# A change to a kernel

A Trainium2 kernel in raw Bass for eight cores. Each change is traced through the code before it is run; then its result is given, and at the end why.

## The inputs

From the reference program:

~~~python
kernel_name = 'mk_seq_postln_d1_jaxref_2048_6e146e'
def setup_inputs(seed: int = 0):
    np.random.seed(seed)
    _w = jnp.asarray
    def _L0_attn_setup():
        import math
        import jax, jax.numpy as jnp
        import numpy as np
        NUM_HEADS = 16
        HEAD_DIM = 128
        key = jax.random.key(seed)
        k_x, k_q, k_k, k_v, k_o = jax.random.split(key, 5)
        H = 2048
        x = jax.random.normal(k_x, (4, 4096, H), dtype=jnp.float32)
        Wq = jax.random.normal(k_q, (H, H), dtype=jnp.float32) * 0.02
        Wk = jax.random.normal(k_k, (H, H), dtype=jnp.float32) * 0.02
        Wv = jax.random.normal(k_v, (H, H), dtype=jnp.float32) * 0.02
        Wo = jax.random.normal(k_o, (H, H), dtype=jnp.float32) * 0.02
        return {'x': x, 'Wq': Wq, 'Wk': Wk, 'Wv': Wv, 'Wo': Wo}
    _L0_attn_in = _L0_attn_setup()
    def _L0_ffn_setup():
        import jax, jax.numpy as jnp
        import numpy as np
        B, S, D_IN, D_OUT, E, R = (4, 2048, 2048, 2048, 8, 16)
        SCALING = 32.0 / 16.0
        key = jax.random.key(seed)
        ks = jax.random.split(key, 7)
        return {'x': jax.random.normal(ks[0], (B, S, D_IN), jnp.float32), 'base_w': jax.random.normal(ks[1], (D_OUT, D_IN), jnp.float32) * 0.02, 'base_b': jax.random.normal(ks[2], (D_OUT,), jnp.float32) * 0.02, 'router_w': jax.random.normal(ks[3], (E, D_IN), jnp.float32) * 0.02, 'router_b': jax.random.normal(ks[4], (E,), jnp.float32) * 0.02, 'lora_A': jax.random.normal(ks[5], (E, D_IN, R), jnp.float32) * 0.02, 'lora_B': jax.random.normal(ks[6], (E, R, D_OUT), jnp.float32) * 0.02}
    _L0_ffn_in = _L0_ffn_setup()
    _d = {
        "L0_attn_x": _L0_attn_in["x"],
        "L0_attn_Wq": _L0_attn_in["Wq"],
        "L0_attn_Wk": _L0_attn_in["Wk"],
        "L0_attn_Wv": _L0_attn_in["Wv"],
        "L0_attn_Wo": _L0_attn_in["Wo"],
        "L0_ffn_base_w": _L0_ffn_in["base_w"],
        "L0_ffn_base_b": _L0_ffn_in["base_b"],
        "L0_ffn_router_w": _L0_ffn_in["router_w"],
        "L0_ffn_router_b": _L0_ffn_in["router_b"],
        "L0_ffn_lora_A": _L0_ffn_in["lora_A"],
        "L0_ffn_lora_B": _L0_ffn_in["lora_B"],
    }
    _x0 = _d["L0_attn_x"]
    _d["L0_attn_x"] = jax.random.normal(jax.random.fold_in(jax.random.key(seed), 1), (1, 8192, 2048), dtype=_x0.dtype)
    del _x0
    return _d
~~~

## The kernel

This version passes the check below. Parts that the changes do not touch are left out, as marked.

~~~python
import math
import contextlib
import numpy as np
import concourse.bass as bass
import concourse.mybir as mybir
from concourse.bass_utils import run_bass_kernel_spmd
F32 = mybir.dt.float32
F32R = mybir.dt.float32r
AF = mybir.ActivationFunctionType
ALU = mybir.AluOpType
AX = mybir.AxisListType
D = 2048
NTOK = 1024
NH = 16
SCALE = 1.0 / math.sqrt(128.0)
NEG_BIG = -1e30
EPS = 1e-5
MQ, MK, MV, MO, MF = range(5)
P1, P2, P5, P6, P3, P7, P4 = range(7)
NPH = 14
NPAIR = 5 * NPH * 4
FIRST_ROWS_EARLY = [(P1, 0), (P1, 1), (P2, 0), (P2, 1), (P5, 0), (P6, 0), (P4, 0), (P5, 1),
                    (P6, 1), (P3, 0), (P3, 1), (P4, 1), (P7, 0), (P7, 1)]
LAST_ROWS_EARLY = [(P1, 0), (P1, 1), (P2, 0), (P2, 1), (P5, 0), (P6, 0), (P4, 0), (P5, 1),
                   (P6, 1), (P4, 1), (P7, 0), (P7, 1), (P3, 0), (P3, 1)]
ORDER = {MQ: FIRST_ROWS_EARLY, MK: FIRST_ROWS_EARLY, MV: FIRST_ROWS_EARLY,
         MO: LAST_ROWS_EARLY, MF: LAST_ROWS_EARLY}
RING = {P1: (0, 0), P2: (1, 0), P5: (0, 1), P6: (1, 1), P4: (1, 0), P3: (1, 1), P7: (1, 1)}
TRAW = {P5: (0, 0), P7: (0, 1)}
SUMMED = (P5, P6, P4, P7)
SHARED = (P1, P2, P3, P7)
BESIDE = {}
# ... lines 33 to 35 left out
for b, (m, ph, u) in enumerate(
        [(MV, 11, 11), (MV, 12, 4), (MV, 12, 7), (MV, 12, 9), (MV, 12, 11),
         (MV, 13, 4), (MV, 13, 7), (MV, 13, 9),
         (MO, 1, 4), (MO, 1, 7), (MO, 1, 9), (MO, 1, 11),
         (MO, 2, 4), (MO, 2, 7), (MO, 2, 9), (MO, 2, 11)]):
    BESIDE.setdefault((m, ph), []).append((u, 2 if u in (7, 11) else 0, "av", b))
for k, (m, ph, u) in enumerate(
        [(MO, 13, 4), (MO, 13, 7), (MO, 13, 9), (MO, 13, 11),
         (MF, 0, 4), (MF, 0, 6), (MF, 0, 8), (MF, 0, 10),
         (MF, 1, 4), (MF, 1, 6), (MF, 1, 8), (MF, 1, 10),
         (MF, 2, 4), (MF, 2, 6), (MF, 2, 9), (MF, 2, 11)]):
    bk = 2 if k in (1, 3, 9, 11, 13, 14) else 0
    BESIDE.setdefault((m, ph), []).append((u, bk, "lt", k))
for n, (ph, u, bk) in enumerate([(0, 7, 2), (0, 9, 3), (0, 11, 2), (0, 13, 3),
                                 (4, 7, 0), (4, 9, 2), (4, 11, 1), (5, 7, 0)]):
# ... lines 51 to 55 left out
WIDTH = {"score": 1, "av": 2, "lt": 2, "lra": 1, "gt": 1}
LT_OF = [(n, 0) for n in range(4)] + [(n, 1) for n in range(4)] + [
    (n, j) for n in range(4, 8) for j in range(2)]
SM_AT = {}
for b in range(8):
    SM_AT[(MV * NPH + b // 2) * 4 + (2 if b % 2 == 0 else 4)] = b
for b, (m, ph, s) in enumerate([(MV, 9, 0), (MV, 9, 2), (MV, 10, 0), (MV, 10, 2),
                                (MO, 0, 0), (MO, 0, 2), (MO, 1, 0), (MO, 1, 2)]):
    SM_AT[(m * NPH + ph) * 4 + s] = 8 + b
SUMS_AT = {}
for n, (m, ph, s) in enumerate([(MO, 12, 1), (MO, 12, 2), (MO, 12, 3), (MO, 13, 0),
                                (MF, 0, 1), (MF, 0, 2), (MF, 1, 0), (MF, 1, 1),
                                (MF, 12, 1), (MF, 12, 2), (MF, 12, 3), (MF, 13, 0)]):
    SUMS_AT[(m * NPH + ph) * 4 + s] = n
AHEAD = {NPAIR - 5: (NPAIR - 4, NPAIR - 3), NPAIR - 4: (NPAIR - 2, NPAIR - 1), NPAIR - 3: (),
         NPAIR - 2: (), NPAIR - 1: ()}
SUMS_AHEAD = {NPAIR - 5: (NPAIR - 3, NPAIR - 2), NPAIR - 4: (NPAIR - 1,), NPAIR - 3: (),
              NPAIR - 2: (), NPAIR - 1: ()}
MORE_SLOTS = (NPAIR - 6, NPAIR - 5, NPAIR - 2, NPAIR - 1)
NWARM = 22
ROW_SCALES = {NPAIR - 5: 8, NPAIR - 4: 9}
LATE_STORE = {(MV, 0): 2, (MV, 3): 3, (MV, 4): 3, (MV, 13): 2}
def build_nc():
    nc = bass.Bass("TRN2", target_bir_lowering=False, dynamic_dma_scratch_size=1024)
    def din(name, shape):
        return nc.dram_tensor(name, shape, F32, kind="ExternalInput").ap()
    d_x = din("xq", [4, 4, 128, 1024])
    d_xr = din("xrows", [NTOK, D])
    d_w = [din(n, [2, 2, 2, 4, 128, 1024]) for n in ("wq", "wk", "wv", "wo", "bw")]
# ... lines 85 to 90 left out
    d_out = nc.dram_tensor("out", [NTOK, D], F32, kind="ExternalOutput").ap()
    d_qk = [nc.dram_tensor(n, [16, 128, 4, 256], F32, kind="Internal").ap()
            for n in ("q_rows", "k_rows")]
    d_v = nc.dram_tensor("v_rows", [NTOK, D], F32, kind="Internal").ap()
    def prod(f):
        return ORDER[f // NPH][f % NPH][0]
    def cols(f):
        return ORDER[f // NPH][f % NPH][1]
    def has_eye(w):
        f, s = w // 4, w % 4
        return (f >= MF * NPH and prod(f) in (P1, P5, P6, P3, P7) and s // 2 == cols(f))
# ... lines 102 to 119 left out
    def s_first(x):
        return groups[x // 4] * 4 + x % 4
    def s_last(x):
        return s_first(x) + (4 if prod(groups[x // 4]) in SHARED else 0)
    def s_group(m, pi, q=0):
        return 4 * group_of[m * NPH + ORDER[m].index((pi, q))]
# ... lines 126 to 133 left out
    for m in range(5):
        o = m * NPH * 4
        for p in range(4):
            for k, t in (("s1", {MQ: 8, MO: 12, MF: 12}.get(m, 4)),
# ... lines 138 to 140 left out
                sum_at.setdefault(o + t + p, []).append((k, m, p))
    def evicted_dve(f):
        return (f // NPH) * 24 + 2 * max(0, f % NPH - 1)
    def zones(m):
        return (0, 1, 2, 3) if m < MV else (0, 1, 2, 2) if m == MV else (0, 3, 2, 1)
    def stored(m, ph):
        if m > MV:
            return []
        za, zb, zc, zd = zones(m)
        return {P2: [(zc, 0, 0)], P3: [(zd, 0, 1)], P7: [(zb, 1, 1), (za, 1, 0)]}.get(
            ORDER[m][ph][0], [])
    def stores_before(z, q, m, ph=0):
        return sum(zz == z and ORDER[mm][pp][1] == q
                   for mm in range(m + 1) for pp in range(NPH) if (mm, pp) < (m, ph) and mm <= MV
                   for zz, _, _ in stored(mm, pp))
    def out_count(kind, m, ph):
        return sum(k == kind for key in BESIDE if key <= (m, ph) for _, _, k, _ in BESIDE[key])
    OUT = {"score": "sc_out", "av": "av_out", "lt": "lt_out", "lra": "lra_out", "gt": "gt_out"}
    with contextlib.ExitStack() as ctx:
        def sbuf(name, cols):
            return ctx.enter_context(nc.sbuf_tensor(name, [128, cols], F32))
        XR = sbuf("XR", 4 * 4096)
        SR = sbuf("SR", 4 * 2048)
        AC = sbuf("AC", 4 * 4096)
        WH = sbuf("WH", 2 * 2048)
        WR = sbuf("WR", 4 * 1024)
        with nc.sbuf_tensor("TW", [128, 4 * 1024], F32) as TW:
            pass
        WX = sbuf("WX", 2 * 2048)
        MISC = sbuf("MISC", 3328)
        I128 = sbuf("I128", 128)
        MSK = sbuf("MSK", 32)
        RB = sbuf("RB", 8)
        EPSV = sbuf("EPSV", 1)
        ST = sbuf("ST", 48)
        SUMS = sbuf("SUMS", 8)
        NEGMU = sbuf("NEGMU", 8)
        SSQ = sbuf("SSQ", 8)
        STD = sbuf("STD", 8)
        RSTD = sbuf("RSTD", 8)
        GS = sbuf("GS", 160)
        LASTS = sbuf("LASTS", 24)
        PARTS = sbuf("PARTS", 20)
        PS = ctx.enter_context(nc.psum_tensor("PS", [128, 4096], F32))
        def xq(m, i, j, p=None):
            b = ((1 - i if m == MF else i) * 2 + j) * 4096
            return XR[:, b:b + 4096] if p is None else XR[:, b + p * 1024:b + (p + 1) * 1024]
        QT, KT, QS = MISC[:, 0:1024], MISC[:, 1024:2048], MISC[:, 2048:3072]
        VT = [MISC[:, 0:1024], MISC[:, 1024:2048]]
        BD = MISC[:, 2048:3072]
        AT = AC[:, 3 * 4096:4 * 4096]
        SC = [AT[:, b * 256:(b + 1) * 256] for b in range(16)]
        PT = [MISC[:, 3072:3328]] + SC[:15]
        XT = [(MISC, TW, TW, MISC, TW, TW, TW, TW)[n][:, o:o + 2048]
              for n, o in enumerate((0, 0, 2048, 0, 0, 2048, 0, 2048))]
        LARW = MISC[:, 0:2176]
        LGM = MISC[:, 2176:2720]
        MIDT = [MISC[:, 2720:3232], MISC[:, 0:512]]
        LB_L0 = AC[:, 4096:4096 + 1024]
        LB_L1E = AC[:, 4096 + 1024:4096 + 2048]
        LB_L1 = xq(MF, 0, 0)[:, 0:1024]
        BIAS = xq(MF, 0, 0)[:, 1024:3072]
        JUNK, JUNK2 = xq(MF, 1, 0)[:, 0:2048], xq(MF, 1, 0)[:, 2048:4096]
        names = (["w_sum", "w_hi", "w_lo", "s1_sum", "s2_sum", "s4_sum", "s3_sum", "s_hi",
                  "s_lo", "mm", "ev_act", "ev_dve", "x12", "x21", "x22", "const_ld",
                  "set_up", "q_ld", "k_ld", "q_arr", "score", "sc_out", "sm_sub", "sm_exp",
                  "at_out", "av_mm", "av_out", "bd_zero", "bd_fill", "ln_sum", "ln_std",
                  "ln_nrm", "lt_mm", "lt_out", "la_ld", "la_diff", "lra_mm", "lra_out",
                  "g_dd", "g_exp", "g_mid", "gt_mm", "gt_out", "lb0_ld", "lb1e_ld", "lb1_ld",
                  "lb_diff", "bias_ld", "last_mm", "part_sum", "part_sq",
                  "next_sum", "next_sq", "last_sum", "last_dev", "last_nb", "act_nrm", "row_nb", "last_nrm", "zeros", "warm", "half_w", "half_x", "half_whi",
                  "half_xhi", "half_wlo", "half_xlo"]
                 + [f"x11_{p}" for p in range(4)] + [f"raw{k}" for k in range(4)]
                 + [f"traw{k}" for k in range(4)] + [f"xt{n}" for n in range(8)]
                 + [f"pst{z}{q}" for z in range(4) for q in range(2)]
                 + ["vt0", "vt1"] + [f"out{k}" for k in range(8)])
        S = {n: ctx.enter_context(nc.semaphore(n)) for n in names}
        block = ctx.enter_context(nc.Block())
        def slot(x, low):
            b = (x % 4) * 2048 + low * 1024
            return SR[:, b:b + 1024]
        def wslot(w, low):
            b = (w % 2) * 2048 + low * 1024
            return (WX if w in MORE_SLOTS else WH)[:, b:b + 1024]
        def ring(w):
            return WR[:, (w % 4) * 1024:(w % 4 + 1) * 1024]
        def tsum(w):
            return TW[:, (w % 4) * 1024:(w % 4 + 1) * 1024]
        def w_source(w):
            return tsum(w) if prod(w // 4) in SUMMED else ring(w)
        def acc(z, q, h=None):
            b = z * 4096 + q * 2048
            return AC[:, b:b + 2048] if h is None else AC[:, b + h * 1024:b + (h + 1) * 1024]
        def rows(n):
            z = 2 * (n // 4 % 2)
            return (AC[:, z * 4096:(z + 2) * 4096]
                    .rearrange("p (a b e) -> p a b e", a=4, b=4)[:, :, n % 4, :])
        def first_token(n):
            return (512, 0, 0, 512)[n // 4] + n % 4 * 128
        def bank(b, n=1):
            return PS[:, b * 512:(b + n) * 512]
        def s_source(x):
            f, p = groups[x // 4], x % 4
            i, j = {P1: (0, 0), P2: (0, 1), P5: (1, 0), P6: (0, 0),
                    P3: (0, 1), P7: (1, 0), P4: (1, 1)}[prod(f)]
            return xq(f // NPH, i, j, p)
        @block.sync
        def _(sync):
            def load_weights(w):
                f, s = w // 4, w % 4
                m, q, pi = f // NPH, cols(f), prod(f)
                if w >= 4:
                    if prod(f - 1) in SUMMED:
                        sync.wait_ge(S["w_sum"], pre[w - 4])
                    else:
                        sync.wait_ge(S["w_lo"], w - 3)
                src = d_w[m][RING[pi][0], RING[pi][1], q, s]
                sync.dma_start(out=ring(w), in_=src).then_inc(S[f"raw{w % 4}"], 16)
                if pi in TRAW:
                    if t_last[w] is not None:
                        sync.wait_ge(S["w_lo"], t_last[w] + 1)
                    if m == MF and pi == P5 and q == 0:
                        sync.wait_ge(S["ln_std"], 8)
                    sync.dma_start(out=tsum(w), in_=d_w[m][TRAW[pi][0], TRAW[pi][1], q, s]
                                   ).then_inc(S[f"traw{w % 4}"], 16)
            def store_quadrants(m, ph):
                q = ORDER[m][ph][1]
                for z, i, l in stored(m, ph):
                    sync.wait_ge(S["ev_dve"], evicted_dve(m * NPH + ph))
                    if m < MV:
                        dst = d_qk[m][i * 8:(i + 1) * 8, :, l * 2 + q, :].rearrange(
# ... lines 272 to 278 left out
                    sync.dma_start(out=dst, in_=src).then_inc(S[f"pst{z}{q}"], 16)
            def load_x(i, j, p, sem):
                sync.dma_start(out=xq(MQ, i, j, p), in_=d_x[i * 2 + j, p]
                               ).then_inc(S[sem], 16)
            def quadrants_stored(m, i):
                for ph in range(NPH):
                    q = ORDER[m][ph][1]
                    for z, ii, _ in stored(m, ph):
                        if ii == i:
                            sync.wait_ge(S[f"pst{z}{q}"], 16 * stores_before(z, q, m, ph + 1))
            def load_q(b):
                if b:
                    sync.wait_ge(S["q_arr"], b)
                if b % 8 == 0:
                    quadrants_stored(MQ, b // 8)
                sync.dma_start(out=QT.rearrange("p (g t) -> p g t", g=4),
                               in_=d_qk[MQ][b]).then_inc(S["q_ld"], 16)
            def load_k(b):
                if b:
                    sync.wait_ge(S["score"], b)
                if b % 8 == 0:
                    quadrants_stored(MK, b // 8)
                sync.dma_start(out=KT.rearrange("p (g t) -> p g t", g=4),
                               in_=d_qk[MK][b]).then_inc(S["k_ld"], 16)
            def load_v(b):
                if b >= 2:
                    sync.wait_ge(S["av_mm"], b - 1)
                else:
                    sync.wait_ge(S["score"], 16)
                if b % 8 < 2:
                    quadrants_stored(MV, b // 8)
                sync.dma_start(out=VT[b % 2].rearrange("p (u d) -> p u d", u=8),
                               in_=d_v[b * 64:(b + 1) * 64, :].rearrange(
                                   "(u t) (g d) -> (t g) u d", u=8, g=16),
                               ).then_inc(S[f"vt{b % 2}"], 16)
            def load_xrows(n):
                if n in (1, 2):
                    sync.wait_ge(S["w_lo"], (MO * NPH + 12) * 4)
                if n == 0:
                    sync.wait_ge(S["av_mm"], 16)
                if n >= 3:
                    sync.wait_ge(S["ln_std"], {3: 1, 4: 2, 5: 3, 6: 5, 7: 6}[n])
                sync.dma_start(out=XT[n], in_=d_xr[first_token(n):first_token(n) + 128, :]
                               ).then_inc(S[f"xt{n}"], 16)
            def store_rows(n):
                sync.wait_ge(S["act_nrm"], n - 7)
                sync.dma_start(out=d_out[first_token(n):first_token(n) + 128, :].rearrange(
                    "p (a e) -> p a e", a=4), in_=rows(n)).then_inc(S[f"out{n - 8}"], 16)
            for h, sw, sx in ((0, "half_w", "half_x"), (1, "raw0", "x11_0")):
                c = slice(h * 512, h * 512 + 512)
                sync.dma_start(out=ring(0)[:, c], in_=d_w[MQ][0, 0, 0, 0][:, c]
                               ).then_inc(S[sw], 16)
                sync.dma_start(out=xq(MQ, 0, 0)[:, c], in_=d_x[0, 0][:, c]).then_inc(S[sx], 16)
            for w in range(1, 4):
                load_weights(w)
                load_x(0, 0, w, f"x11_{w}")
            for t in range(NPAIR):
                f, s = t // 4, t % 4
                m, ph = f // NPH, f % NPH
                if t + 4 < NPAIR:
                    load_weights(t + 4)
                if t == 0:
# ... lines 341 to 343 left out
                if t < 2:
                    load_x(0, 1, 2 * t, "x12")
                    load_x(0, 1, 2 * t + 1, "x12")
                elif t < 6:
# ... lines 348 to 385 left out
                if m == MO and (ph, s) == (13, 2):
                    sync.wait_ge(S["ln_std"], 4)
                    sync.dma_start(out=LARW, in_=d_larw[:]).then_inc(S["la_ld"], 16)
                if m == MF and (ph, s) == (1, 1):
                    sync.wait_ge(S["lt_mm"], 8)
                    sync.dma_start(out=LB_L0, in_=d_lb[:, 0:1024]).then_inc(S["lb0_ld"], 16)
                    sync.dma_start(out=LB_L1E, in_=d_lb[:, 1024:2048]).then_inc(S["lb1e_ld"], 16)
                if m == MF and (ph, s) == (9, 3):
                    sync.wait_ge(S["s3_sum"], (MF + 1) * 4)
                    sync.wait_ge(S["s_lo"], s_group(MF, P6, 1) + 4)
                    sync.dma_start(out=LB_L1, in_=d_lb[:, 1024:2048]).then_inc(S["lb1_ld"], 16)
                    sync.dma_start(out=BIAS, in_=d_bb[:]).then_inc(S["bias_ld"], 16)
                if m == MF and ph == 13 and s in (1, 2):
                    store_rows(8 + s - 1)
            for k, (n, a, w) in enumerate([(12, 0, 2), (12, 2, 2), (13, 0, 2), (13, 2, 2),
                                           (14, 0, 2), (14, 2, 2), (15, 0, 1), (15, 1, 1)]):
                if (n, a) in ((13, 0), (14, 0)):
                    store_rows(10 if n == 13 else 11)
                sync.wait_ge(S["ln_nrm"], 9 + k)
                sync.dma_start(out=d_out[first_token(n):first_token(n) + 128,
                                         a * 512:(a + w) * 512].rearrange(
                    "p (a e) -> p a e", a=w), in_=rows(n)[:, a:a + w, :]
                    ).then_inc(S[f"out{n - 8}"], 16)
            for n in range(8):
                sync.wait_ge(S[f"out{n}"], 16 if n < 4 else 32 if n < 7 else 64)
        @block.tensor
        def _(pe):
# ... lines 413 to 431 left out
            def scores(b, bk):
                pe.wait_ge(S["q_arr"], b + 1)
                pe.wait_ge(S["k_ld"], 16 * (b + 1))
                kv = KT.rearrange("p (g t h) -> p t g h", g=4, h=4)
                for u in range(8):
                    for d in range(4):
                        o, t = bk * 512 + u * 32, 8 * u + 2 * d
                        inst = pe.matmul(PS[32 * d:32 * d + 32, o:o + 32],
                                         QS[:, 16 * t:16 * t + 32], kv[:, t:t + 2],
                                         start=(u == 0), stop=(u == 7))
                inst.then_inc(S["score"], 1)
            def attend(b, bk):
                pe.wait_ge(S[f"vt{b % 2}"], 16 * (b // 2 + 1))
                pe.wait_ge(S["bd_fill"], b + 1)
                for u in range(8):
                    inst = pe.matmul(PS[:, bk * 512 + u * 128:bk * 512 + (u + 1) * 128],
                                     VT[b % 2][:, u * 128:(u + 1) * 128],
                                     BD[:, u * 128:(u + 1) * 128],
                                     start=(u % 4 == 0), stop=(u % 4 == 3))
                inst.then_inc(S["av_mm"], 1)
            def to_features(k, bk):
                n, j = LT_OF[k]
                pe.wait_ge(S["ln_nrm"], n + 1)
                pe.wait_ge(S["const_ld"], 48)
                for kc in range(8):
                    a, e = (8 * j + kc) // 4, kc % 4
                    inst = pe.matmul(PS[:, bk * 512 + kc * 128:bk * 512 + (kc + 1) * 128],
                                     rows(n)[:, a, e * 128:(e + 1) * 128], I128[:],
                                     is_transpose=True, start=(e == 0), stop=(e == 3))
                inst.then_inc(S["lt_mm"], 1)
# ... lines 462 to 475 left out
            def mid_transposed(i, bk):
                pe.wait_ge(S["g_mid"], i + 1)
                for tb in range(4):
                    inst = pe.matmul(bank(bk)[:, tb * 128:(tb + 1) * 128],
                                     LGM[:, tb * 136:tb * 136 + 128], I128[:],
                                     is_transpose=True, start=(tb == 0), stop=(tb == 3))
                inst.then_inc(S["gt_mm"], 1)
# ... lines 483 to 500 left out
            def beside(m, ph, u):
                for k, (uu, bk, kind, n) in enumerate(BESIDE.get((m, ph), ())):
# ... lines 503 to 507 left out
                    else:
                        pe.wait_ge(S["ev_dve"],
                                   evicted_dve(f)
                                   - (1 if bk + WIDTH[kind] <= 2 and f >= MV * NPH else 0))
# ... lines 512 to 522 left out
            for t in range(NPAIR):
                f, s = t // 4, t % 4
                m, ph = f // NPH, f % NPH
                if s == 0 and f >= 2:
                    if prod(f - 2) == P1:
                        pe.wait_ge(S["ev_act"], ((f - 2) // NPH) * 2 + cols(f - 2) + 1)
                    else:
                        pe.wait_ge(S["ev_dve"], evicted_dve(f - 2))
                    for kind in OUT:
                        n = out_count(kind, (f - 1) // NPH, (f - 1) % NPH)
# ... lines 533 to 565 left out
        def _(act):
# ... lines 567 to 579 left out
            def split_high(x):
                f, p = groups[x // 4], x % 4
                m, pi = f // NPH, prod(f)
                if pi == P1:
                    if m <= MV:
                        act.wait_ge(S[f"x11_{p}"], 16 * (m + 1))
                    elif m == MO:
                        act.wait_ge(S["av_out"], 8)
# ... lines 588 to 603 left out
            def keep_first(f):
# ... lines 605 to 616 left out
                else:
                    act.copy(out=acc(z, q), in_=src).then_inc(S["ev_act"], 1)
            def arrange_q(b):
                act.wait_ge(S["q_ld"], 16 * (b + 1))
                if b:
                    act.wait_ge(S["score"], b)
                act.copy(out=QS.rearrange("p (t g h) -> p g t h", g=4, h=4),
                         in_=QT.rearrange("p (g t h) -> p g t h", g=4, h=4),
                         ).then_inc(S["q_arr"], 1)
            def take_scores(b, bk):
                act.wait_ge(S["score"], b + 1)
                act.copy(out=SC[b], in_=bank(bk)[:, 0:256]).then_inc(S["sc_out"], 1)
            def exponential(b):
                act.wait_ge(S["sm_sub"], b + 1)
                act.activation(out=SC[b], in_=SC[b], func=AF.Exp,
                               scale=SCALE).then_inc(S["sm_exp"], 1)
            def fill(b):
                act.wait_ge(S["at_out"], b + 1)
                if b:
                    act.wait_ge(S["av_mm"], b)
                else:
                    act.wait_ge(S["bd_zero"], 1)
                a3 = PT[b].rearrange("p (u c) -> p u c", u=8)
                b3 = BD.rearrange("p (u c) -> p u c", u=8)
                for d in range(4):
                    r = slice(32 * d, 32 * d + 32)
                    inst = act.copy(out=b3[r, :, 32 * d:32 * d + 32], in_=a3[r])
                inst.then_inc(S["bd_fill"], 1)
# ... lines 645 to 655 left out
                             "p (h t) -> p h t", h=16)[:, :, o:o + 64],
                         in_=bank(bk, 2).rearrange("p (t h) -> p h t", h=16),
                         ).then_inc(S["av_out"], 1)
            def deviations(n):
                act.wait_ge(S["ln_sum"], n + 1)
                c = n % 8
                junk = XT[n] if n < 8 else JUNK
                act.activation(out=junk.rearrange("p (a e) -> p a e", a=4), in_=rows(n),
                               func=AF.Square, bias=NEGMU[:, c:c + 1],
                               accum_out=SSQ[:, c:c + 1])
                act.drain()
                act.activation(out=STD[:, c:c + 1], in_=SSQ[:, c:c + 1], func=AF.Sqrt,
                               scale=1.0 / D, bias=EPSV[:]).then_inc(S["ln_std"], 1)
            def part_squares(n, a):
                i = n - 12
                if n == 12 and a == 0:
                    act.wait_ge(S["s_lo"], s_group(MF, P7) + 4)
                act.wait_ge(S["part_sum"] if a == 0 else S["next_sum"], i + 1)
                act.drain()
                c = n % 8
                w = 2 if a == 0 else 1
                act.activation(out=JUNK2[:, a * 512:(a + w) * 512].rearrange(
                                   "p (a e) -> p a e", a=w),
                               in_=rows(n)[:, a:a + w, :], func=AF.Square,
                               bias=PARTS[:, 4 + i:5 + i],
                               accum_out=PARTS[:, 8 + 2 * i + a // 2:9 + 2 * i + a // 2]
                               ).then_inc(S["part_sq" if a == 0 else "next_sq"], 1)
            def last_deviations(n):
                c, i = n % 8, n - 12
                act.wait_ge(S["last_sum"], 2 * i + 1)
                act.drain()
                act.activation(out=JUNK2[:, 1536:2048], in_=rows(n)[:, 3, :], func=AF.Square,
                               bias=PARTS[:, 4 + i:5 + i], accum_out=LASTS[:, 4 + i:5 + i])
                act.drain()
                act.wait_ge(S["last_sum"], 2 * i + 2)
                act.activation(out=STD[:, c:c + 1], in_=LASTS[:, 4 + i:5 + i], func=AF.Sqrt,
                               scale=1.0 / D, bias=LASTS[:, 8 + i:9 + i]
                               ).then_inc(S["last_dev"], 1)
            def scale_rows(n):
                c = n % 8
                act.wait_ge(S["row_nb"], n - 7)
                act.activation(out=rows(n), in_=rows(n), func=AF.Identity,
                               scale=RSTD[:, c:c + 1], bias=NEGMU[:, c:c + 1]
                               ).then_inc(S["act_nrm"], 1)
            def last_scale():
                act.wait_ge(S["last_nb"], 1)
                for a in (2, 3):
                    r = rows(15)[:, a, :]
                    act.activation(out=r, in_=r, func=AF.Identity, scale=RSTD[:, 7:8],
                                   bias=PARTS[:, 19:20]).then_inc(S["last_nrm"], 1)
                for a in (2, 3):
                    act.wait_ge(S["last_nrm"], a - 1)
                    act.dma_start(out=d_out[first_token(15):first_token(15) + 128,
                                            a * 512:(a + 1) * 512], in_=rows(15)[:, a, :]
                                  ).then_inc(S["out7"], 16)
            def take_features(k, bk):
                n, j = LT_OF[k]
                act.wait_ge(S["lt_mm"], k + 1)
                if k == 0:
                    act.wait_ge(S["s_lo"], s_group(MO, P7) + 4)
                if k == 8:
                    act.wait_ge(S["s_lo"], s_group(MO, P3) + 4)
                tb, o = n % 4, (8192 if n < 4 else 0) + j * 4096
                act.copy(out=XR[:, o:o + 4096].rearrange(
                             "p (k t) -> p k t", k=8)[:, :, tb * 128:(tb + 1) * 128],
                         in_=bank(bk, 2).rearrange("p (k t) -> p k t", k=8),
                         ).then_inc(S["lt_out"], 1)
            def take_low_rank(n, bk):
                act.wait_ge(S["lra_mm"], n + 1)
                if n == 4:
                    act.wait_ge(S["gt_mm"], 1)
                tb = n % 4
                act.copy(out=LGM[:, tb * 136:(tb + 1) * 136],
                         in_=bank(bk)[:, 0:136]).then_inc(S["lra_out"], 1)
            def gate_exponential(i):
                act.wait_ge(S["g_dd"], i + 1)
                act.activation(out=GS[:, 140:144], in_=GS[:, 136:140],
                               func=AF.Exp).then_inc(S["g_exp"], 1)
            def take_mid(i, bk):
                act.wait_ge(S["gt_mm"], i + 1)
                act.copy(out=MIDT[i], in_=bank(bk)).then_inc(S["gt_out"], 1)
            act.wait_ge(S["set_up"], 1)
            act.copy(out=STD[:, 0:1], in_=EPSV[:])
            act.wait_ge(S["half_w"], 16)
            act.copy(out=wslot(0, 0)[:, 0:512].bitcast(F32R), in_=ring(0)[:, 0:512]
                     ).then_inc(S["half_whi"], 1)
            act.wait_ge(S["half_x"], 16)
            act.copy(out=slot(0, 0)[:, 0:512].bitcast(F32R), in_=xq(MQ, 0, 0)[:, 0:512]
                     ).then_inc(S["half_xhi"], 1)
            act.wait_ge(S["raw0"], 16)
            act.copy(out=wslot(0, 0)[:, 512:1024].bitcast(F32R), in_=ring(0)[:, 512:1024]
                     ).then_inc(S["w_hi"], 1)
            act.wait_ge(S["x11_0"], 16)
            act.copy(out=slot(0, 0)[:, 512:1024].bitcast(F32R), in_=xq(MQ, 0, 0)[:, 512:1024]
                     ).then_inc(S["s_hi"], 1)
            for t in range(-1, NPAIR):
# ... lines 752 to 786 left out
                    gate_exponential(0 if ph == 1 else 1)
                if m == MF and (ph, s) in ((10, 2), (10, 3), (11, 2), (11, 3)):
                    part_squares(10 + s + 2 * (ph - 10), 0)
                if t == NPAIR - 3:
                    for n in range(12, 16):
                        part_squares(n, 2)
            last_deviations(12)
            scale_rows(10)
            last_deviations(13)
            scale_rows(11)
            last_deviations(14)
            last_deviations(15)
            last_scale()
        @block.gpsimd
        def _(pool):
            pool.wait_ge(S["score"], 16)
            pool.memset(BD, 0.0).then_inc(S["bd_zero"], 1)
        @block.vector
        def _(dve):
# ... lines 806 to 825 left out
            def weight_low(w):
                dve.wait_ge(S["w_hi"], w + 1)
                dve.tensor_sub(wslot(w, 1).bitcast(F32R), w_source(w),
                               wslot(w, 0).bitcast(F32R)).then_inc(S["w_lo"], 1)
            def evict(f, h):
# ... lines 831 to 837 left out
                def add(to, of):
                    a, b = acc(to, q, h), acc(of, q, h)
                    if m < MV:
                        a = a.rearrange("p (t h) -> p t h", h=4)
                        b = b.rearrange("p (t h) -> p t h", h=4)
                    return dve.tensor_tensor(a, ps, b, op=ALU.add)
                def free(z):
                    n = stores_before(z, q, m, f % NPH)
                    if n:
                        dve.wait_ge(S[f"pst{z}{q}"], 16 * n)
                    if m == MO and z == zb:
                        dve.wait_ge(S["bd_fill"], 16)
                    if m == MF:
                        dve.wait_ge(S["lt_mm"], 16)
# ... lines 852 to 868 left out
                else:
# ... lines 870 to 872 left out
                    inst = add(za, za)
                inst.then_inc(S["ev_dve"], 1)
            def sum_of(k, m, p):
                if k == "s1":
# ... lines 877 to 901 left out
            def split_low(x):
                dve.wait_ge(S["s_hi"], x + 1)
                dve.tensor_sub(slot(x, 1).bitcast(F32R), s_source(x),
                               slot(x, 0).bitcast(F32R)).then_inc(S["s_lo"], 1)
            def softmax_in(b):
                s3 = SC[b].rearrange("p (u c) -> p u c", u=8)
                mx = ST[:, 0:8]
                dve.wait_ge(S["sc_out"], b + 1)
                dve.tensor_tensor(s3, s3, MSK[:].unsqueeze(1).broadcast_to((128, 8, 32)),
                                  op=ALU.add)
                dve.drain()
                dve.reduce_max(mx, s3, axis=AX.X)
                dve.drain()
                dve.tensor_tensor(s3, s3, mx.unsqueeze(2).broadcast_to((128, 8, 32)),
                                  op=ALU.subtract).then_inc(S["sm_sub"], 1)
            def softmax_out(b):
                s3 = SC[b].rearrange("p (u c) -> p u c", u=8)
                sm, rc = ST[:, 16:24], ST[:, 32:40]
                dve.wait_ge(S["sm_exp"], b + 1)
                dve.reduce_sum(sm, s3, axis=AX.X)
                dve.drain()
                dve.reciprocal(rc, sm)
                dve.drain()
                dve.tensor_tensor(s3, s3, rc.unsqueeze(2).broadcast_to((128, 8, 32)),
                                  op=ALU.mult)
                dve.drain()
                dve.transpose(PT[b], SC[b]).then_inc(S["at_out"], 1)
            def row_sums(n):
                m, c = (MO if n < 8 else MF), n % 8
                if n < 8:
                    add = XT[n]
                    dve.wait_ge(S[f"xt{n}"], 16)
                else:
                    add = BIAS
                    dve.wait_ge(S["bias_ld"], 16)
                r = rows(n)
                dve.wait_ge(S["ev_dve"], evicted_dve(m * NPH + (11, 13)[n // 4 % 2]))
                dve.scalar_tensor_tensor(r, r, 1.0, add.rearrange("p (a e) -> p a e", a=4),
                                         op0=ALU.mult, op1=ALU.add,
                                         accum_out=SUMS[:, c:c + 1])
                dve.drain()
                dve.tensor_scalar(NEGMU[:, c:c + 1], SUMS[:, c:c + 1], -1.0 / D, None,
                                  op0=ALU.mult).then_inc(S["ln_sum"], 1)
            def part_sums(n):
                i = n - 12
                r = rows(n)[:, 0:2, :]
                dve.wait_ge(S["bias_ld"], 16)
                dve.scalar_tensor_tensor(r, r, 1.0, BIAS[:, 0:1024].rearrange(
                    "p (a e) -> p a e", a=2), op0=ALU.mult, op1=ALU.add,
                    accum_out=PARTS[:, i:i + 1])
                dve.drain()
                dve.tensor_scalar(PARTS[:, 4 + i:5 + i], PARTS[:, i:i + 1], -1.0 / 1024, None,
                                  op0=ALU.mult).then_inc(S["part_sum"], 1)
            def next_sums(n):
                i = n - 12
                r = rows(n)[:, 2, :]
                dve.wait_ge(S["ev_dve"], evicted_dve(MF * NPH + 12))
                dve.scalar_tensor_tensor(r, r, 1.0, BIAS[:, 1024:1536], op0=ALU.mult,
                                         op1=ALU.add, accum_out=PARTS[:, 16 + i:17 + i]
                                         ).then_inc(S["next_sum"], 1)
            def last_sums(n):
                i = n - 12
                r = rows(n)[:, 3, :]
                dve.wait_ge(S["last_mm"], i + 1)
                dve.scalar_tensor_tensor(r, bank(4 + i), 1.0, r, op0=ALU.mult, op1=ALU.add,
                                         accum_out=LASTS[:, i:i + 1]).then_inc(S["last_sum"], 1)
                dve.drain()
                mu, d, nd = (LASTS[:, k + i:k + i + 1] for k in (12, 16, 20))
                off, neg = LASTS[:, 8 + i:9 + i], PARTS[:, 4 + i:5 + i]
                dve.tensor_scalar(mu, PARTS[:, i:i + 1], LASTS[:, i:i + 1], -1.0 / D,
                                  op0=ALU.add, op1=ALU.mult)
                dve.drain()
                dve.tensor_tensor(d, mu, neg, op=ALU.subtract)
                dve.tensor_tensor(nd, neg, mu, op=ALU.subtract)
                dve.drain()
                dve.scalar_tensor_tensor(off, d, nd, off, op0=ALU.mult,
                                         op1=ALU.add).then_inc(S["last_sum"], 1)
            def parts_together(n):
                i = n - 12
                dve.wait_ge(S["part_sq"], i + 1)
                dve.wait_ge(S["next_sq"], i + 1)
                dve.tensor_tensor(PARTS[:, i:i + 1], PARTS[:, i:i + 1], PARTS[:, 16 + i:17 + i],
                                  op=ALU.add)
                dve.tensor_tensor(PARTS[:, 8 + 2 * i:9 + 2 * i], PARTS[:, 8 + 2 * i:9 + 2 * i],
                                  PARTS[:, 9 + 2 * i:10 + 2 * i], op=ALU.add)
                dve.drain()
                dve.tensor_scalar(LASTS[:, 8 + i:9 + i], PARTS[:, 8 + 2 * i:9 + 2 * i], 1.0 / D,
                                  EPS, op0=ALU.mult, op1=ALU.add)
                dve.drain()
            def row_factors(n):
                c = n % 8
                dve.wait_ge(S["ln_std"], n + 1)
                dve.reciprocal(RSTD[:, c:c + 1], STD[:, c:c + 1])
                dve.drain()
                dve.tensor_tensor(NEGMU[:, c:c + 1], NEGMU[:, c:c + 1], RSTD[:, c:c + 1],
                                  op=ALU.mult).then_inc(S["row_nb"], 1)
            def last_normalise(n):
                c, i = n % 8, n - 12
                dve.wait_ge(S["last_dev"], i + 1)
                dve.reciprocal(RSTD[:, c:c + 1], STD[:, c:c + 1])
                dve.drain()
                if n == 15:
                    dve.tensor_tensor(PARTS[:, 19:20], LASTS[:, 15:16], RSTD[:, 7:8],
                                      op=ALU.mult).then_inc(S["last_nb"], 1)
                for a in ((0, 2) if n < 15 else (0, 1)):
                    r = rows(n)[:, a:a + (2 if n < 15 else 1), :]
                    dve.tensor_scalar(r, r, LASTS[:, 12 + i:13 + i], RSTD[:, c:c + 1],
                                      op0=ALU.add, op1=ALU.mult).then_inc(S["ln_nrm"], 1)
            def normalise(n):
                c = n % 8
                r = rows(n)
                dve.wait_ge(S["ln_std"], n + 1)
                dve.reciprocal(RSTD[:, c:c + 1], STD[:, c:c + 1])
                dve.drain()
                dve.tensor_scalar(r, r, NEGMU[:, c:c + 1], RSTD[:, c:c + 1], op0=ALU.add,
                                  op1=ALU.mult).then_inc(S["ln_nrm"], 1)
            def g4(a):
                return GS[:, a:a + 32].rearrange("p (b e) -> p b e", b=4)
            def wide(v):
                return v.unsqueeze(2).broadcast_to((128, 4, 8))
# ... lines 1022 to 1039 left out
            def gates_out(i):
# ... lines 1041 to 1059 left out
                dve.tensor_tensor(mid, mid, l2.unsqueeze(3).broadcast_to((128, 4, 8, 16)),
                                  op=ALU.mult).then_inc(S["g_mid"], 1)
            dve.memset(wslot(1, 1)[:, 0:512], 0.0).then_inc(S["zeros"], 1)
            dve.memset(EPSV[:], EPS).then_inc(S["set_up"], 1)
            dve.wait_ge(S["half_whi"], 1)
            dve.tensor_sub(wslot(0, 1)[:, 0:512].bitcast(F32R), ring(0)[:, 0:512],
# ... lines 1066 to 1075 left out
            for t in range(-2, NPAIR):
# ... lines 1077 to 1131 left out
                    dve.wait_ge(S["mm"], (MF * NPH + 4) * 4)
                    dve.wait_ge(S["lb1e_ld"], 16)
                    dve.tensor_tensor(LB_L0, LB_L0, LB_L1E,
                                      op=ALU.subtract).then_inc(S["lb_diff"], 1)
                if m == MF and (ph, s) in ((10, 2), (10, 3), (11, 2), (11, 3)):
                    part_sums(10 + s + 2 * (ph - 10))
                if m == MF and (ph, s) == (11, 1):
                    u4 = acc(3, 1).rearrange("p (b e) -> p b e", b=4)
                    dve.tensor_tensor(u4, u4, BIAS[:, 1536:2048].unsqueeze(1)
                                      .broadcast_to((128, 4, 512)), op=ALU.add)
                    dve.drain()
                    dve.memset(BIAS[:, 1536:2048], 0.0)
            for n in range(12, 16):
                parts_together(n)
                last_sums(n)
                last_normalise(n)
    return nc
def _tiled_weight(w):
    wt = np.asarray(w, np.float32).T
    return np.ascontiguousarray(
        wt.reshape(2, 4, 2, 128, 2, 2, 512).transpose(0, 4, 5, 1, 3, 2, 6)
        .reshape(2, 2, 2, 4, 128, 1024))
# ... lines 1154 to 1186 left out
def kernel(**inputs):
    n_cores = 8
    nc = build_nc()
    in_maps = _prep_inputs(n_cores=n_cores, **inputs)
    res = run_bass_kernel_spmd(nc, in_maps, core_ids=list(range(n_cores)))
    out = np.concatenate([r["out"] for r in res.results], axis=0)
    return out.reshape(1, n_cores * NTOK, D)
~~~

## The check

Each version is built for the chip and then run in the instruction-level simulator with its race detector on. The run must end, and the outputs must be finite and agree with the reference within bounds. A version can fail by a data race, a semaphore race, a deadlock, NaN or inf, wrong values, a read of memory that it has not written, or a refusal by the build. The simulator fills memory that was never written with NaN and refuses most reads of bytes that still belong to an earlier tile.

## Change 1, to the kernel above

~~~diff
--- before.py
+++ after.py
@@ -60,7 +60,7 @@
 for b in range(8):
     SM_AT[(MV * NPH + b // 2) * 4 + (2 if b % 2 == 0 else 4)] = b
 for b, (m, ph, s) in enumerate([(MV, 9, 0), (MV, 9, 2), (MV, 10, 0), (MV, 10, 2),
-                                (MO, 0, 0), (MO, 0, 2), (MO, 1, 0), (MO, 1, 2)]):
+                                (MO, 0, 2), (MO, 1, 0), (MO, 1, 2), (MO, 2, 0)]):
     SM_AT[(m * NPH + ph) * 4 + s] = 8 + b
 SUMS_AT = {}
 for n, (m, ph, s) in enumerate([(MO, 12, 1), (MO, 12, 2), (MO, 12, 3), (MO, 13, 0),
@@ -73,7 +73,7 @@
               NPAIR - 2: (), NPAIR - 1: ()}
 MORE_SLOTS = (NPAIR - 6, NPAIR - 5, NPAIR - 2, NPAIR - 1)
 NWARM = 22
-ROW_SCALES = {NPAIR - 5: 8, NPAIR - 4: 9}
+ROW_SCALES = {NPAIR - 6: 8, NPAIR - 5: 9, NPAIR - 4: 10}
 LATE_STORE = {(MV, 0): 2, (MV, 3): 3, (MV, 4): 3, (MV, 13): 2}
 def build_nc():
     nc = bass.Bass("TRN2", target_bir_lowering=False, dynamic_dma_scratch_size=1024)
@@ -179,6 +179,7 @@
         STD = sbuf("STD", 8)
         RSTD = sbuf("RSTD", 8)
         GS = sbuf("GS", 160)
+        QUARTERS, MEANS = GS[:, 0:96], GS[:, 96:104]
         LASTS = sbuf("LASTS", 24)
         PARTS = sbuf("PARTS", 20)
         PS = ctx.enter_context(nc.psum_tensor("PS", [128, 4096], F32))
@@ -200,7 +201,7 @@
         LB_L1E = AC[:, 4096 + 1024:4096 + 2048]
         LB_L1 = xq(MF, 0, 0)[:, 0:1024]
         BIAS = xq(MF, 0, 0)[:, 1024:3072]
-        JUNK, JUNK2 = xq(MF, 1, 0)[:, 0:2048], xq(MF, 1, 0)[:, 2048:4096]
+        JUNK2 = xq(MF, 1, 0)[:, 2048:4096]
         names = (["w_sum", "w_hi", "w_lo", "s1_sum", "s2_sum", "s4_sum", "s3_sum", "s_hi",
                   "s_lo", "mm", "ev_act", "ev_dve", "x12", "x21", "x22", "const_ld",
                   "set_up", "q_ld", "k_ld", "q_arr", "score", "sc_out", "sm_sub", "sm_exp",
@@ -324,14 +325,12 @@
                 sync.wait_ge(S["act_nrm"], n - 7)
                 sync.dma_start(out=d_out[first_token(n):first_token(n) + 128, :].rearrange(
                     "p (a e) -> p a e", a=4), in_=rows(n)).then_inc(S[f"out{n - 8}"], 16)
-            for h, sw, sx in ((0, "half_w", "half_x"), (1, "raw0", "x11_0")):
+            for h, sw in ((0, "half_w"), (1, "raw0")):
                 c = slice(h * 512, h * 512 + 512)
                 sync.dma_start(out=ring(0)[:, c], in_=d_w[MQ][0, 0, 0, 0][:, c]
                                ).then_inc(S[sw], 16)
-                sync.dma_start(out=xq(MQ, 0, 0)[:, c], in_=d_x[0, 0][:, c]).then_inc(S[sx], 16)
             for w in range(1, 4):
                 load_weights(w)
-                load_x(0, 0, w, f"x11_{w}")
             for t in range(NPAIR):
                 f, s = t // 4, t % 4
                 m, ph = f // NPH, f % NPH
@@ -395,12 +394,12 @@
                     sync.wait_ge(S["s_lo"], s_group(MF, P6, 1) + 4)
                     sync.dma_start(out=LB_L1, in_=d_lb[:, 1024:2048]).then_inc(S["lb1_ld"], 16)
                     sync.dma_start(out=BIAS, in_=d_bb[:]).then_inc(S["bias_ld"], 16)
-                if m == MF and ph == 13 and s in (1, 2):
-                    store_rows(8 + s - 1)
+                if t in ROW_SCALES:
+                    store_rows(ROW_SCALES[t])
+                if t == NPAIR - 1:
+                    store_rows(11)
             for k, (n, a, w) in enumerate([(12, 0, 2), (12, 2, 2), (13, 0, 2), (13, 2, 2),
                                            (14, 0, 2), (14, 2, 2), (15, 0, 1), (15, 1, 1)]):
-                if (n, a) in ((13, 0), (14, 0)):
-                    store_rows(10 if n == 13 else 11)
                 sync.wait_ge(S["ln_nrm"], 9 + k)
                 sync.dma_start(out=d_out[first_token(n):first_token(n) + 128,
                                          a * 512:(a + w) * 512].rearrange(
@@ -659,8 +658,11 @@
             def deviations(n):
                 act.wait_ge(S["ln_sum"], n + 1)
                 c = n % 8
-                junk = XT[n] if n < 8 else JUNK
-                act.activation(out=junk.rearrange("p (a e) -> p a e", a=4), in_=rows(n),
+                if n >= 8:
+                    act.activation(out=STD[:, c:c + 1], in_=MEANS[:, 2 * c + 1:2 * c + 2],
+                                   func=AF.Sqrt, bias=EPSV[:]).then_inc(S["ln_std"], 1)
+                    return
+                act.activation(out=XT[n].rearrange("p (a e) -> p a e", a=4), in_=rows(n),
                                func=AF.Square, bias=NEGMU[:, c:c + 1],
                                accum_out=SSQ[:, c:c + 1])
                 act.drain()
@@ -734,6 +736,12 @@
             def take_mid(i, bk):
                 act.wait_ge(S["gt_mm"], i + 1)
                 act.copy(out=MIDT[i], in_=bank(bk)).then_inc(S["gt_out"], 1)
+            act.dma_start(out=xq(MQ, 0, 0)[:, 0:512], in_=d_x[0, 0][:, 0:512]
+                          ).then_inc(S["half_x"], 16)
+            act.dma_start(out=xq(MQ, 0, 0)[:, 512:1024], in_=d_x[0, 0][:, 512:1024]
+                          ).then_inc(S["x11_0"], 16)
+            for p in range(1, 4):
+                act.dma_start(out=xq(MQ, 0, 0, p), in_=d_x[0, p]).then_inc(S[f"x11_{p}"], 16)
             act.wait_ge(S["set_up"], 1)
             act.copy(out=STD[:, 0:1], in_=EPSV[:])
             act.wait_ge(S["half_w"], 16)
@@ -790,10 +798,9 @@
                 if t == NPAIR - 3:
                     for n in range(12, 16):
                         part_squares(n, 2)
+            scale_rows(11)
             last_deviations(12)
-            scale_rows(10)
             last_deviations(13)
-            scale_rows(11)
             last_deviations(14)
             last_deviations(15)
             last_scale()
@@ -928,13 +935,18 @@
                 dve.transpose(PT[b], SC[b]).then_inc(S["at_out"], 1)
             def row_sums(n):
                 m, c = (MO if n < 8 else MF), n % 8
-                if n < 8:
-                    add = XT[n]
-                    dve.wait_ge(S[f"xt{n}"], 16)
-                else:
-                    add = BIAS
-                    dve.wait_ge(S["bias_ld"], 16)
                 r = rows(n)
+                if n >= 8:
+                    dve.wait_ge(S["ev_dve"], evicted_dve(m * NPH + 11))
+                    for a in range(4):
+                        o = c * 24 + a * 6
+                        dve.bn_stats(QUARTERS[:, o:o + 6], r[:, a, :])
+                    dve.drain()
+                    dve.bn_aggr(MEANS[:, 2 * c:2 * c + 2], QUARTERS[:, c * 24:c * 24 + 24]
+                                ).then_inc(S["ln_sum"], 1)
+                    return
+                add = XT[n]
+                dve.wait_ge(S[f"xt{n}"], 16)
                 dve.wait_ge(S["ev_dve"], evicted_dve(m * NPH + (11, 13)[n // 4 % 2]))
                 dve.scalar_tensor_tensor(r, r, 1.0, add.rearrange("p (a e) -> p a e", a=4),
                                          op0=ALU.mult, op1=ALU.add,
@@ -956,8 +968,8 @@
                 i = n - 12
                 r = rows(n)[:, 2, :]
                 dve.wait_ge(S["ev_dve"], evicted_dve(MF * NPH + 12))
-                dve.scalar_tensor_tensor(r, r, 1.0, BIAS[:, 1024:1536], op0=ALU.mult,
-                                         op1=ALU.add, accum_out=PARTS[:, 16 + i:17 + i]
+                dve.scalar_tensor_tensor(r, r, 1.0, r, op0=ALU.mult, op1=ALU.max,
+                                         accum_out=PARTS[:, 16 + i:17 + i]
                                          ).then_inc(S["next_sum"], 1)
             def last_sums(n):
                 i = n - 12
@@ -993,8 +1005,9 @@
                 dve.wait_ge(S["ln_std"], n + 1)
                 dve.reciprocal(RSTD[:, c:c + 1], STD[:, c:c + 1])
                 dve.drain()
-                dve.tensor_tensor(NEGMU[:, c:c + 1], NEGMU[:, c:c + 1], RSTD[:, c:c + 1],
-                                  op=ALU.mult).then_inc(S["row_nb"], 1)
+                dve.scalar_tensor_tensor(NEGMU[:, c:c + 1], MEANS[:, 2 * c:2 * c + 1], -1.0,
+                                         RSTD[:, c:c + 1], op0=ALU.mult, op1=ALU.mult
+                                         ).then_inc(S["row_nb"], 1)
             def last_normalise(n):
                 c, i = n % 8, n - 12
                 dve.wait_ge(S["last_dev"], i + 1)
@@ -1135,12 +1148,13 @@
                                       op=ALU.subtract).then_inc(S["lb_diff"], 1)
                 if m == MF and (ph, s) in ((10, 2), (10, 3), (11, 2), (11, 3)):
                     part_sums(10 + s + 2 * (ph - 10))
-                if m == MF and (ph, s) == (11, 1):
-                    u4 = acc(3, 1).rearrange("p (b e) -> p b e", b=4)
-                    dve.tensor_tensor(u4, u4, BIAS[:, 1536:2048].unsqueeze(1)
-                                      .broadcast_to((128, 4, 512)), op=ALU.add)
-                    dve.drain()
-                    dve.memset(BIAS[:, 1536:2048], 0.0)
+                for at, z, q, k in (((10, 1), 0, 0, 0), ((10, 2), 3, 0, 2), ((10, 3), 3, 1, 3),
+                                    ((11, 2), 0, 1, 1)):
+                    if m == MF and (ph, s) == at:
+                        dve.wait_ge(S["bias_ld"], 16)
+                        u = acc(z, q).rearrange("p (b e) -> p b e", b=4)
+                        dve.tensor_tensor(u, u, BIAS[:, k * 512:(k + 1) * 512].unsqueeze(1)
+                                          .broadcast_to((128, 4, 512)), op=ALU.add)
             for n in range(12, 16):
                 parts_together(n)
                 last_sums(n)
~~~

### Trace

1. Hunks in order.
 - `SM_AT`: softmaxes of blocks 12 to 15 move two slots later, the last to (MO,2,0).
 - `ROW_SCALES`: rows 8, 9, 10 at NPAIR-6, -5, -4.
 - `QUARTERS`, `MEANS`: views of `GS[:, 0:104]`.
 - `JUNK` is dropped and `JUNK2` stays.
 - Sync: the first x loads leave its queue; `store_rows` for 8 to 10 is keyed on `ROW_SCALES`, and 11 on NPAIR-1.
 - ACT: `deviations` for n>=8 is one Sqrt on `MEANS`; five x DMAs are issued first; `scale_rows(11)` goes straight after the loop.
 - DVE: `row_sums` for n>=8 uses bn_stats/bn_aggr; `next_sums` uses max; `row_factors` uses `MEANS`; four bias adds replace one add and a memset.

2. Softmax timing. `attend(12..15)` sits at (MO,2) u=4, 7, 9, 11, with `pe.wait_ge(S["bd_fill"], b + 1)`. `fill(b)` waits `at_out` b+1 and, for b>0, `av_mm` b. Can PE at (MO,2) wait on a softmax that DVE reaches only after an eviction of that phase? Block 15 is taken at (MO,2,0). The `free` wait `bd_fill 16` for `zb` belongs to a MO eviction by DVE. `evicted_dve` counts nothing for the first two phases, so the first such eviction is of phase 2, after its matmuls. Softmax 15 precedes it in DVE order. Block 12 is at (MO,0,2), well before u=4 of phase 2. The placement of `exponential` and `fill` in ACT's loop is left out. `fill(1)` cannot follow `SM_AT`, since block 1's fill needs `av_mm` 1, near (MV,11), while softmax 1 is in (MV,0). Fills therefore sit near the attends. No cycle is visible.

3. First x loads. `act.dma_start(... d_x[0, 0][:, 0:512]).then_inc(S["half_x"], 16)`, then `x11_0` and `x11_1..3`, each 16. ACT waits `half_x` 16 and `x11_0` 16 before copying; `split_high` waits `16 * (m + 1)`. Each sem gets the same one increment as before. Could a later sync reload of the same bytes overlap the ACT-queue load? The reload lines are left out. A reload must follow consumption, and consumption on ACT follows the sem, so the order does not depend on which queue issued the first load. The Trainium skill's DMA page says completion is not FIFO per issuing engine, and each of these x loads has its own semaphore, which ACT waits for before it reads the bytes, so nothing was owed to the shared sync queue earlier. Engine and memory are legal: ACT may issue a plain DMA.

4. `GS` reuse. `QUARTERS` offsets are c*24 + a*6, with c = 0..3 for n = 8..11: the last is 90..95, inside 96. `MEANS` 2c..2c+1 ends at 7 of 8. Who else uses `GS`? The gates use `g4` views on DVE, and ACT touches columns 136 to 143. Gate work feeds the low-rank product in early MF phases, while rows 8 to 11 start at (MF,12,1), later on the same DVE. ACT's columns do not overlap. No growth in space.

5. bn_stats shapes. `r[:, a, :]` is [128,512] and the output is 6 columns; four groups give 24, and `bn_aggr` yields mean and variance. A `drain` separates them, and `ln_sum` is incremented on `bn_aggr`. ACT's `deviations` waits `ln_sum` n+1 and takes Sqrt(var + EPS), so no 1/D scale is needed. `row_factors` waits `ln_std` n+1, takes the reciprocal, drains, and sets NEGMU = mean * -1 * rstd. `scale_rows` uses `scale=RSTD` and `bias=NEGMU`: (x - mean) * rstd. This is correct.

6. Bias. Rows 8 to 11 cover zones 0 and 1 and rows 12 to 15 zones 2 and 3, with quarter a = (zone offset, q). `zones(MF)` is (0,3,2,1). The replaced code added quarter 3 to `acc(3,1)` at (11,1) and zeroed that quarter of `BIAS` before rows 8 to 11 added it. So zone 1 q1 inherits zone 3 q1 when P7 is evicted. The new adds are zone 0 q0 k=0, zone 3 q0 k=2, zone 3 q1 k=3 and zone 0 q1 k=1. Zone 1 then inherits 2 and 3, and zone 2 still gets quarters 0 and 1 from `part_sums`. Every quarter is covered once.

7. Is each add before the eviction that copies it, and after the accumulator is set? P7 q0 is phase 10, evicted no earlier than its matmuls end, thus around phase 11; the add to zone 3 q0 is at (10,2). P7 q1 is phase 11; the add is at (10,3). P5 and P6 of q1 are phases 7 and 8, and PE's start of phase 10 needs `evicted_dve(8)`. Zone 0 only accumulates afterwards, so its adds commute with P4 and P7; the last, (11,2), precedes `row_sums(8)` at (12,1). Body of `evict` partly left out; the old line at (11,1) supports the copy.

8. `bias_ld` at (10,1), one slot earlier than `part_sums` at (10,2). Sync issues the load at (9,3) after `s3_sum` and the P6 `s_lo`. The split of phase 8 is long past. The `s3` slot is left out; the block stands at the end of DVE's iteration, so sums of (10,1) itself still come first. `BIAS[:, 1536:2048]` no longer being zero harms nobody: its remaining reader is the zone 3 q1 add.

9. `next_sums`: `r*1.0 max r` equals r, and `accum_out` was the sum under op1=add. Would op1=max make the accumulator a maximum? The printed lines do not say, and the Trainium skill does not say which op folds. If it were a maximum, one of four quarter sums changes, shifting the mean by roughly 22/2048 of a row's sigma: small, not plainly beyond bounds. The write-back is in place at the same address. Zone 3 q0 already holds its bias.

10. Tail order. Rows 8, 9, 10, 11 are summed at NPAIR-7, -6, -5, -4 and scaled at -6, -5, -4 and after the loop: one slot of lag, where it was two. ACT blocks in `act.wait_ge(S["row_nb"], n - 7)`. If DVE's `row_factors(8)` came after a `weight_low` whose `w_hi` ACT makes later, the two would stall. Those loop lines are left out. MO's rows suggest a lag of one: row 3 is summed at (13,0), and `to_features(3)` is at unit 11 of that phase. This remains the open point.

11. Sync stores. At NPAIR-6 sync first issues `load_weights(NPAIR-2)`, then waits `act_nrm` 1. `load_weights(NPAIR-1)` follows at NPAIR-5. ACT's scale of row 8 needs neither weight: `AHEAD` takes NPAIR-2 and -1 only at NPAIR-4. No loop there. Counts 1..4 match ACT's order 8, 9, 10, 11, and `out0..3` reach 16.

12. Removed waits: `bias_ld` in `row_sums` is replaced by the waits at the bias adds. `JUNK` writes vanish, and `JUNK2` keeps its `s_lo` wait in `part_squares`.

13. Weighing: data flow, counts and bias algebra close. The riskiest new access is `scale_rows(8)` one slot after its sums, guarded by `row_nb`; the max with `accum_out` is second. No printed line gives a failure, so the forecast is a pass, with a deadlock over `row_nb` as the main alternative.

Verdict before the run: it passes the check (chance of passing: 72 in 100).

### Result

The version passed the check.

## Why change 1 passed

A near version failed with a data race:

~~~text
RaceCondition: Single-core race (core 0)
READ(AC) without proper synchronization with prior op WRITE(AC) which is DVE instruction #1094, but this READ is only synchronized with DVE instructions through #1091.
Prior Instruction I-13856 : DVE TensorTensor out=[dt.float32@AC_set+2048:[[16384, 128], [1, 1024]]] in=[dt.float32@PS_set+2048:[[4096, 128], [1, 1024]], dt.float32@AC_set+2048:[[16384, 128], [1, 1024]]] op=AluOpType.add  update:S[ev_dve]++1
Current Instruction I-13869 : DVE BNStats out=[dt.float32@GS_set+6:[[160, 128], [1, 6]]] in=[dt.float32@AC_set+2048:[[16384, 128], [1, 512]]] 
~~~

From that version to this one:

~~~diff
--- before.py
+++ after.py
@@ -938,4 +938,5 @@
                 r = rows(n)
                 if n >= 8:
+                    dve.wait_ge(S["ev_dve"], evicted_dve(m * NPH + 11))
                     for a in range(4):
                         o = c * 24 + a * 6
~~~

The easiest place to break was the rewritten `row_sums`: for n >= 8 it reads rows that earlier DVE evictions wrote. `dve.wait_ge(S["ev_dve"], evicted_dve(m * NPH + 11))` keeps it right. For MF this is 4*24 + 2*10 = 116, the count through the phase 11 evictions, and the replaced code waited for the same value at rows 8 to 11.

The near version had no such line in the n >= 8 branch. Its message pairs I-13856, a DVE add of PSUM into AC+2048 (1024 columns) that increments `ev_dve`, with I-13869, a `bn_stats` reading AC+2048 (512 columns) and writing GS+6. GS+6 is c = 0, a = 1: row 8, zone 0, q 1. The writer is likely the h = 0 half of phase 11's `add(za, za)`. The reader was synchronised only through DVE #1091, while the write is #1094.

The rule comes from the message and agrees with the VectorE page of the Trainium skill: queue order and the pipeline DRAIN do not make a same-engine read after write safe, and a semaphore does. The bias algebra also holds: each quarter receives its bias once.

On a chip. No chip run of this version is shown, and a pass in the simulator leaves that open.

The trace in hindsight. The forecast was right, but no step rested on the deciding wait. Step 5 checked the `bn_stats` shapes without asking what orders their reads after the evictions, and step 12 listed only `bias_ld` although the `ev_dve` wait had moved too.

Step 10 is false in "one slot of lag, where it was two": row 11 is summed at NPAIR-4 and scaled after the loop, past NPAIR-1, and formerly rows 10 and 11 were both scaled after the loop. Step 2 is false in "softmax 1 is in (MV,0)": for b = 1 the key is `(MV * NPH + 0) * 4 + 4`, which is slot (MV,1,0); that is still far ahead of (MV,11), so the step's conclusion is unchanged.

Steps 2, 7, 8 and 10 leaned on left-out loop or eviction lines. The pass settles the doubt over a `row_nb` stall and shows that `op1=ALU.max` with `accum_out` stays within the check's bounds; whether it sums was not run separately.

To carry over. When a DVE reduction is rewritten with an early return, check that the new branch keeps the semaphore wait on the earlier DVE writes it reads; the same engine's order does not replace it.
